# A change to a kernel

A Trainium2 kernel in raw Bass. Each change is traced through the code before it is run; then its result is given, and at the end why.

## The inputs

From the reference program:

~~~python
kernel_name = 'mk_decoder_preln_d1_seqx_r4_e64f81'
~~~

The reference program's inputs, by name, type and shape:

~~~text
x: float32 [8, 256, 512]
ctx_2048: float32 [8, 256, 512]
L0_attn_Wq: float32 [512, 512]
L0_attn_Wk: float32 [512, 128]
L0_attn_Wv: float32 [512, 128]
L0_attn_Wo: float32 [512, 512]
L0_xattn_ssm_kernel: float32 [32, 512]
L0_xattn_D: float32 [32]
L0_ffn_w_gate: float32 [2048, 512]
L0_ffn_w_up: float32 [2048, 512]
L0_ffn_w_down: float32 [512, 2048]
L0_ffn_subln_weight: float32 [2048]
~~~

## The kernel

This version passes the check below. Parts that the changes do not touch are left out, as marked.

~~~python
from contextlib import ExitStack
import concourse.bass as bass
from concourse import mybir
ALU = mybir.AluOpType
ACT = mybir.ActivationFunctionType
AX = mybir.AxisListType
BF16 = mybir.dt.bfloat16
F32 = mybir.dt.float32
F32R = mybir.dt.float32r
I32 = mybir.dt.int32
P = 128
B, T, C = 8, 256, 512
TT = T // P
CK = C // P
HKV, G, DH = 4, 4, 32
HQ = HKV * G
NV = TT * HKV
H2, HD = 32, 8
L = C
LB = L // P
PAIRS = HD * (HD + 1) // 2
WIDE = 64
CW = HD + HD // 2
SHIFTS = 3
EW = CW
KROW = 640
FF = 2048
NT = B * TT
WCH = 12
PIECES = WCH * FF // C
EARLY = 9
LN_EPS, RMS_EPS, SUB_EPS, Q_EPS = 1e-5, 1.1920929e-07, 1e-6, 1e-5
RSQRT_GUESS = float(0x5F3759DF)
MAGIC = 12582912.0
class Signal:
    def __init__(self, sem, per):
        self.sem, self.per = sem, per
    def at(self, turn, n):
        return turn * self.per + n
def wait(eng, signal, turn, n):
    eng.wait_ge(signal.sem, signal.at(turn, n))
def apart(eng):
    eng.nop(nofuse=True)
def some(n):
    return not isinstance(n, int) or n > 0
def spread(ap, n):
    return ap[:, :, None].broadcast_to([ap.shape[0], ap.shape[1], n])
def attention(nc, ctx, m, x, xt, ctxt, wq, wv, wo, ssm, dskip, wall, krows):
    def sb(name, shape, dt=F32):
        return ctx.enter_context(nc.sbuf_tensor(name, shape, dt))
    def sig(name, per=1):
        return Signal(ctx.enter_context(nc.semaphore(name)), per)
    NH = HKV + HQ
    wq_s, wv_s, wo_s = sb("wq_s", [P, CK, C]), sb("wv_s", [P, CK, P]), sb("wo_s", [P, CK, C])
    stats, mv = sb("stats", [P, TT, 6]), sb("mv", [P, TT, 2])
    ev1 = sb("ev1", [P, TT])
# ... lines 57 to 61 left out
    rqk = sb("rqk", [P, TT, NH])
# ... lines 63 to 74 left out
    half = sb("half", [P, TT])
# ... lines 76 to 78 left out
    SB, MB, OB, TB = m.ps[:, 0:2, :], m.ps[:, 2:4, :], m.ps[:, 4:6, :], m.ps[:, 6:8, :]
    norms = TB[:, 1, :].rearrange("p (a t n) -> p a t n", t=TT, n=P // 2)
    ssq, ve2, gr, nt = (norms[:, a, :, 0:NH] for a in range(4))
# ... lines 82 to 85 left out
    c_wqsum, c_wvsum, c_wq, c_wv = (sig(n) for n in ("c_wqsum", "c_wvsum", "c_wq", "c_wv"))
# ... lines 87 to 89 left out
    s_bn1, s_mv1, s_ve1, s_ev1, s_rs1 = sig("s_bn1", 2), sig("s_mv1", 2), sig("s_ve1"), sig("s_ev1"), sig("s_rs1")
    s_q, s_v, s_ps = sig("s_q", 2), sig("s_v"), sig("s_ps", 2 * HKV)
    s_sq, s_vn, s_khi, s_klo = sig("s_sq", 3), sig("s_vn"), sig("s_khi"), sig("s_klo")
    s_ssq, s_ve2, s_nr, s_qn, s_ks = sig("s_ssq", 2), sig("s_ve2"), sig("s_nr", 11), sig("s_qn", 2), sig("s_ks")
    s_qt, s_qhi, s_qlo, s_kt, s_kx = sig("s_qt", 2), sig("s_qhi", 2), sig("s_qlo", 2), sig("s_kt", 2), sig("s_kx", 2)
    s_sc, s_e, s_vo, s_den, s_pv = sig("s_sc", 16), sig("s_e", 16), sig("s_vo"), sig("s_den", 2), sig("s_pv", 2)
# ... lines 96 to 102 left out
    def score(n):
        return n // 2 % HKV, n % 2, n // (2 * HKV)
    block = ctx.enter_context(nc.Block())
    @block.sync
    def _(sp):
        def next_rows(i):
            wait(sp, s_q, i, 2)
            sp.dma_start(xt_s, xt[bass.ds(i + 1, 1)].rearrange("o p k t -> (o p) k t")).then_inc(d_xt.sem, 16)
        def spread_q(i):
            wait(sp, s_qhi, i, 2)
            wait(sp, s_qlo, i, 2)
            for kv in range(HKV):
                for row in range(4):
                    sp.dma_start(qx[row * DH:(row + 1) * DH, kv, :], qpart[row % 2][kv * DH:(kv + 1) * DH, :]
                                 ).then_inc(d_qx[kv].sem, 16)
        x_in = x.rearrange("b (t p) c -> p b t c", p=P)
        x_all = m.x.rearrange("p (t b) c -> p b t c", t=TT)
        sp.dma_start(xt_first, xt[0]).then_inc(d_xt0.sem, 16)
        sp.dma_start(wv_s[:], wv.rearrange("(k p) n -> p k n", p=P)).then_inc(d_wv.sem, 16)
        sp.dma_start(wq_s[:], wq.rearrange("(k p) n -> p k n", p=P)).then_inc(d_wq.sem, 16)
        sp.dma_start(x_all[:, 0], x_in[:, 0]).then_inc(d_x0.sem, 16)
        sp.dma_start(xt_s, xt[1]).then_inc(d_xt.sem, 16)
# ... lines 125 to 159 left out
    def _(pe):
        def column_sums(bank, w, done):
            for k in range(CK):
                mm = pe.matmul(bank, m.ones[:], w[:, k, :], start=(k == 0), stop=(k == CK - 1))
            mm.then_inc(done.sem, 1)
        def v(i, t, rows=xt_s):
            if t == 0 and rows is xt_s:
                wait(pe, d_xt, i - 1, 16)
                wait(pe, s_qhi, i - 1, 1)
                wait(pe, s_qlo, i - 1, 1)
            for k in range(CK):
                mm = pe.matmul(TB[:, 0, t * P:(t + 1) * P], rows[:, k, t * P:(t + 1) * P], wv_s[:, k, :],
                               start=(k == 0), stop=(k == CK - 1))
            if t == TT - 1:
                mm.then_inc(s_v.sem, 1)
        def q(i, t, k, rows=xt_s):
            mm = pe.matmul(MB[:, t, :], rows[:, k, t * P:(t + 1) * P], wq_s[:, k, :],
                           start=(k == 0), stop=(k == CK - 1))
            if k == CK - 1:
                mm.then_inc(s_q.sem, 1)
        def q_transpose(i, after=True):
            wait(pe, s_klo, i, 1)
            for t in range(TT):
                wait(pe, s_qn, i, t + 1)
                if after and t == 0:
                    wait(pe, s_q2e, i - 2, 1)
                for k in range(CK):
                    mm = pe.transpose(TB[:, t, k * P:(k + 1) * P], qn[:, t, k * P:(k + 1) * P], m.ident[:])
                mm.then_inc(s_qt.sem, 1)
        def k_transpose(i):
            for kv in range(HKV):
                for t in range(TT):
                    mm = pe.transpose(MB[:, kv // 2, (kv % 2 * TT + t) * P:(kv % 2 * TT + t + 1) * P],
                                      kparts[:, t * HKV + kv, :, :, :].rearrange("p a b d -> p (a b d)"), m.ident[:])
                if kv % 2 == 1:
                    mm.then_inc(s_kt.sem, 1)
        def scores(i, n):
            kv, s, gp = score(n)
            if n < 2 * HKV and s == 0:
                wait(pe, d_qx[kv], i, 4 * 16)
            if n in (0, HKV):
                wait(pe, s_kx, i, kv // 2 + 1)
            if n >= 2:
                wait(pe, s_e, i, n - 1)
            pe.matmul(SB[:, n % 2, :], kx[:, kv, s * P:(s + 1) * P].bitcast(F32R),
                      qx[:, kv, gp * C:(gp + 1) * C].bitcast(F32R), start=True, stop=True).then_inc(s_sc.sem, 1)
        def q2_transpose(i, t, has_next=True):
            wait(pe, s_xn2, i, t + 1)
            if has_next and t == 0:
                wait(pe, s_klo, i + 2, 1)
            elif has_next:
                wait(pe, s_qlo, i + 2, 2)
            else:
                wait(pe, s_q2e, i - 1, t + 1)
            for k in range(CK):
                mm = pe.transpose(TB[:, t, k * P:(k + 1) * P], xn2[:, t, k * P:(k + 1) * P], m.ident[:])
            mm.then_inc(s_q2t.sem, 1)
        def sum_weights(i, gp, has_prev):
            wait(pe, s_ps, i, HKV * (gp + 1))
            if gp == 0 and has_prev:
                wait(pe, s_x1, i - 1, 2)
            for kv in range(HKV):
                mm = pe.matmul(weight_bank[gp][kv * DH:(kv + 1) * DH, :], m.ones[:, 0:DH], pts[:, (gp * HKV + kv) % 6, :],
                               start=True, stop=True)
            mm.then_inc(s_den.sem, 1)
        def sum_values(i, gp, s, has_prev):
            if s == 0:
                wait(pe, s_e, i, 2 * HKV * (gp + 1))
            if s == 0 and gp == 0:
                wait(pe, s_vo, i, 1)
                if has_prev:
                    wait(pe, s_x1, i - 1, 1)
            for kv in range(HKV):
                mm = pe.matmul(value_bank[gp][kv * DH:(kv + 1) * DH, :], vo[:, s, kv * DH:(kv + 1) * DH],
                               pt[:, s, kv, gp * C:(gp + 1) * C], start=(s == 0), stop=(s == TT - 1))
            if s == TT - 1:
                mm.then_inc(s_pv.sem, 1)
        def project(i, k):
            wait(pe, s_y, i, max(k, 1))
            for t in range(TT):
                mm = pe.matmul(OB[:, t, :], yt[:, k, t * P:(t + 1) * P], wo_s[:, k, :],
                               start=(k == 0), stop=(k == CK - 1))
                if k == CK - 1:
                    mm.then_inc(s_wo.sem, 1)
        def turn(i, has_prev=True, has_next=True):
            scores(i, 0)
            scores(i, 1)
            for t in range(TT):
                if has_next:
                    v(i + 1, t)
                scores(i, 2 + t)
            for n in range(TT * CK):
                if has_next:
                    q(i + 1, n // CK, n % CK)
                if n == 6:
                    sum_weights(i, 0, has_prev)
                scores(i, 4 + n)
            scores(i, 12)
            sum_values(i, 0, 0, has_prev)
            scores(i, 13)
            sum_values(i, 0, 1, has_prev)
            scores(i, 14)
            if has_prev:
                q2_transpose(i - 1, 0, has_next)
            scores(i, 15)
            for s in range(TT):
                sum_values(i, 1, s, has_prev)
            sum_weights(i, 1, has_prev)
            if has_next:
                q_transpose(i + 1, after=has_prev)
            if not has_prev:
                pe.wait_ge(d_wo.sem, 16)
            for k in range(2):
                project(i, k)
            if has_next:
                k_transpose(i + 1)
            else:
                pe.wait_ge(c_sum.sem, 1)
                pe.matmul(MB[:, 0, 0:3], m.ones[:], wsum[:], start=True, stop=True).then_inc(c_tot.sem, 1)
            if has_prev:
                q2_transpose(i - 1, 1, has_next)
            for k in range(2, CK):
                project(i, k)
        pe.wait_ge(c_ones.sem, 1)
        pe.wait_ge(d_xt0.sem, 16)
        column_sums(OB[:, 0, 0:T], xt_first, c_xsum)
        pe.wait_ge(d_wv.sem, 16)
        pe.wait_ge(c_xc.sem, CK)
        for t in range(TT):
            v(0, t, rows=xt_first)
        pe.wait_ge(d_wq.sem, 16)
        for n in range(TT * CK):
            q(0, n // CK, n % CK, rows=xt_first)
        column_sums(SB[:, 1, 0:P], wv_s, c_wvsum)
        column_sums(SB[:, 0, :], wq_s, c_wqsum)
        pe.wait_ge(c_ident.sem, 2)
        q_transpose(0, after=False)
        k_transpose(0)
        pe.wait_ge(c_wv.sem, 1)
        pe.wait_ge(c_wq.sem, CK)
        turn(0, has_prev=False)
        with pe.Fori(1, B - 2) as i:
            turn(i)
        turn(B - 2)
        turn(B - 1, has_next=False)
        pe.wait_ge(m.d_toep[0].sem, 16)
        pe.wait_ge(m.s_kv.sem, 1)
        pe.wait_ge(c_mean.sem, 1)
        convolutions(pe, m, 0).then_inc(m.s_conv.sem, 1)
        for t in range(TT):
            wait(pe, s_q2e, B - 2, t + 1)
            q2_transpose(B - 1, t, has_next=False)
    @block.scalar
    def _(act):
        v = TB[:, 0, 0:TT * P]
        def k_square(i):
            wait(act, s_v, i, 1)
            act.activation(sq[:, :, 0:P], v.rearrange("p (t n) -> p t n", t=TT), ACT.Square).then_inc(s_sq.sem, 1)
        def k_high(i):
            act.copy(kparts[:, :, 0, :, :].bitcast(F32R),
                     v.rearrange("p (n d) -> p n d", d=DH)[:, :, None, :].broadcast_to([P, NV, 2, DH])
                     ).then_inc(s_khi.sem, 1)
        def v_copy(i, first=False):
            if not first:
                wait(act, s_vo, i - 1, 1)
            act.copy(vn.rearrange("p t n -> p (t n)"), v).then_inc(s_vn.sem, 1)
        def q_square(i, t):
            wait(act, s_q, i, t + 1)
            act.activation(sq[:, t, P:P + C], MB[:, t, :], ACT.Square).then_inc(s_sq.sem, 1)
        def qk_out(i, sums=False):
            def q_high(t):
                wait(act, s_qt, i, t + 1)
                act.copy(qpart[0].rearrange("p (g t) -> p g t", g=G)[:, :, t * P:(t + 1) * P].bitcast(F32R),
                         TB[:, t, :].rearrange("p (k t) -> p k t", k=CK)).then_inc(s_qhi.sem, 1)
            q_high(0)
            q_high(1)
# ... lines 336 to 341 left out
        def exponential(i, n):
            kv, s, gp = score(n)
            if n == 0:
                wait(act, s_ks, i, 1)
            wait(act, s_sc, i, n + 1)
            c = s * HKV + kv
            act.activation(pt[:, s, kv, gp * C:(gp + 1) * C], SB[:, n % 2, :],
                           ACT.Exp, scale=kscale[:, c:c + 1]).then_inc(s_e.sem, 1)
        def q2_out(i, t):
            wait(act, s_q2t, i, t + 1)
            act.copy(m.qo.rearrange("p l b n -> p l (b n)")[:, :, bass.ds(i * T + t * P, P)],
                     TB[:, t, :].rearrange("p (k t) -> p k t", k=CK)).then_inc(s_q2e.sem, 1)
        def project(i, has_prev):
            for t in range(TT):
                wait(act, s_wo, i, t + 1)
                if t == 0 and has_prev:
                    wait(act, s_sso, i - 1, 2)
                elif t == 1:
                    wait(act, s_sso, i, 1)
                act.activation(osq, OB[:, t, :], ACT.Square, accum_out=sso[:, t:t + 1]
                               ).then_inc(s_sso.sem, 1)
        def weight_sums(i, r):
            act.wait_ge(d_ws[r].sem, i * 16)
            act.activation(wst[:, r, :], wst[:, r, :], ACT.Abs,
                           accum_out=m.wabs[:, bass.ds((i - 1) * 2 + r, 1)]).then_inc(s_abs.sem, 1)
        def turn(i, has_prev=True, has_next=True):
            for n in range(3):
                exponential(i, n)
            if has_next:
                if has_prev:
                    wait(act, s_sso, i - 1, 2)
                k_square(i + 1)
            exponential(i, 3)
            if has_next:
                k_high(i + 1)
            exponential(i, 4)
            if has_next:
                v_copy(i + 1)
            for n in range(5, 8):
                exponential(i, n)
            if has_next:
                q_square(i + 1, 0)
            for n in range(8, 11):
                exponential(i, n)
            if has_next:
                q_square(i + 1, 1)
            for n in range(11, 16):
                exponential(i, n)
            if has_prev:
                q2_out(i - 1, 0)
            if has_next and has_prev:
                weight_sums(i, 0)
            if has_next:
                qk_out(i + 1, sums=has_prev)
            if has_prev:
                q2_out(i - 1, 1)
            project(i, has_prev)
# ... lines 399 to 404 left out
        turn(0, has_prev=False)
        with act.Fori(1, B - 2) as i:
            turn(i)
        turn(B - 2)
        turn(B - 1, has_next=False)
        for t in range(TT):
            q2_out(B - 1, t)
    @block.vector
    def _(dve):
        def row(i, t):
            return m.x[:, bass.ds(t * B + i, 1), :].rearrange("p o c -> p (o c)")
        def layer_norm_stats(i, stats, mv, ve, bn, agg, var):
            apart(dve)
            for t in range(TT):
                nc.vector.bn_stats(stats[:, t, :], row(i, t)).then_inc(bn.sem, 1)
            for t in range(TT):
                wait(dve, bn, i, t + 1)
                apart(dve)
                nc.vector.bn_aggr(mv[:, t, :], stats[:, t, :]).then_inc(agg.sem, 1)
            wait(dve, agg, i, 2)
            nc.vector.tensor_scalar(ve[:], mv[:, :, 1], LN_EPS, None, ALU.add).then_inc(var.sem, 1)
        def rows_var(i, first=False):
            if not first:
                wait(dve, s_rs1, i - 1, 1)
            layer_norm_stats(i, stats, mv, ve1, s_bn1, s_mv1, s_ve1)
            nc.vector.tensor_scalar(ev1[:], mv[:, :, 1], LN_EPS, RMS_EPS, ALU.add, ALU.mult).then_inc(s_ev1.sem, 1)
        def centre(w, sums, summed, done):
            dve.wait_ge(summed.sem, 1)
            nc.vector.scalar_tensor_tensor(w, sums, -1.0 / C, w, ALU.mult, ALU.add).then_inc(done.sem, 1)
        def k_low(i):
            wait(dve, s_khi, i, 1)
            wait(dve, s_vn, i, 1)
            nc.vector.tensor_tensor(kparts[:, :, 1, :, :].bitcast(F32R),
                                    TB[:, 0, 0:TT * P].rearrange("p (n d) -> p n d", d=DH)[:, :, None, :]
                                    .broadcast_to([P, NV, 2, DH]),
                                    kparts[:, :, 0, :, :], ALU.subtract).then_inc(s_klo.sem, 1)
        def qk_sums(i, t, after=False):
            wait(dve, s_sq, i, t + 2)
            if after:
                wait(dve, s_q2e, i - 3, 2)
            nc.vector.tensor_reduce(ssq[:, t, :], sq[:, t, :].rearrange("p (n d) -> p n d", d=DH),
                                    AX.X, ALU.add).then_inc(s_ssq.sem, 1)
        def qk_norms(i):
            wait(dve, s_ssq, i, 2)
            wait(dve, s_ev1, i, 1)
            nc.vector.scalar_tensor_tensor(ve2, ssq, 1.0 / DH, spread(ev1[:], NH), ALU.mult, ALU.add
                                           ).then_inc(s_ve2.sem, 1)
            wait(dve, s_ve2, i, 1)
            nc.vector.tensor_scalar(nt.bitcast(I32), ve2.bitcast(I32), 1, None, ALU.logical_shift_right
                                    ).then_inc(s_nr.sem, 1)
            wait(dve, s_nr, i, 1)
            nc.vector.tensor_scalar(rqk[:].bitcast(I32), nt.bitcast(I32), -1.0, RSQRT_GUESS, ALU.mult, ALU.add
                                    ).then_inc(s_nr.sem, 1)
            for k in range(3):
                wait(dve, s_nr, i, 3 * k + 2)
                nc.vector.tensor_tensor(gr, ve2, rqk[:], ALU.mult).then_inc(s_nr.sem, 1)
                wait(dve, s_nr, i, 3 * k + 3)
                nc.vector.scalar_tensor_tensor(nt, gr, -0.5, rqk[:], ALU.mult, ALU.mult).then_inc(s_nr.sem, 1)
                wait(dve, s_nr, i, 3 * k + 4)
                nc.vector.scalar_tensor_tensor(rqk[:], nt, 1.5, rqk[:], ALU.add, ALU.mult).then_inc(s_nr.sem, 1)
        def q_normalise(i):
            wait(dve, s_nr, i, 11)
            for t in range(TT):
                nc.vector.tensor_tensor(qn[:, t, :].rearrange("p (h d) -> p h d", d=DH),
                                        MB[:, t, :].rearrange("p (h d) -> p h d", d=DH),
                                        spread(rqk[:, t, HKV:NH], DH), ALU.mult
                                        ).then_inc(s_qn.sem, 1)
        def k_scales(i, first=False):
            if not first:
                wait(dve, s_e, i - 1, 16)
            nc.vector.tensor_scalar(kscale.rearrange("p (t k) -> p t k", t=TT), rqk[:, :, 0:HKV], 1.0, None, ALU.mult).then_inc(s_ks.sem, 1)
        def q_low(i):
            for t in range(TT):
                low, high = (qp.rearrange("p (g t) -> p g t", g=G)[:, :, t * P:(t + 1) * P]
                             for qp in (qpart[1], qpart[0]))
                wait(dve, s_qhi, i, t + 1)
                nc.vector.tensor_tensor(low.bitcast(F32R), TB[:, t, :].rearrange("p (k t) -> p k t", k=CK), high,
                                        ALU.subtract).then_inc(s_qlo.sem, 1)
        y = yt.rearrange("p g t -> p (g t)")
        pieces = ((0, 0, C), (1, 0, C // 2), (1, C // 2, C))
        def invert_sums(i, n):
            gp, a, b = pieces[n]
            wait(dve, s_den, i, gp + 1)
            nc.vector.reciprocal(y[:, gp * C + a:gp * C + b], weight_bank[gp][:, a:b]).then_inc(s_rd.sem, 1)
        def outputs(i, n):
            gp, a, b = pieces[n]
            wait(dve, s_pv, i, gp + 1)
            wait(dve, s_rd, i, n + 1)
            nc.vector.tensor_tensor(y[:, gp * C + a:gp * C + b], value_bank[gp][:, a:b], y[:, gp * C + a:gp * C + b],
                                    ALU.mult).then_inc(s_y.sem, 1)
        def residual(i):
            wait(dve, s_sso, i, 2)
            nc.vector.tensor_scalar(ve3[:], sso[:], 1.0 / C, RMS_EPS, ALU.mult, ALU.add).then_inc(s_ve3.sem, 1)
            wait(dve, s_ro, i, 1)
            for t in range(TT):
                nc.vector.scalar_tensor_tensor(row(i, t), OB[:, t, :], ro[:, t:t + 1], row(i, t),
                                               ALU.mult, ALU.add).then_inc(s_x1.sem, 1)
            wait(dve, s_x1, i, 2)
            layer_norm_stats(i, stats2, mv2, ve4, s_bn2, s_mv2, s_ve4)
        def residual_norm(i):
            wait(dve, s_rs4, i, 1)
            for t in range(TT):
                nc.vector.tensor_scalar(xn2[:, t, :], row(i, t), mv2[:, t, 0:1], rs4[:, t:t + 1],
                                        ALU.subtract, ALU.mult).then_inc(s_xn2.sem, 1)
        def weight_sums():
            dve.wait_ge(s_abs.sem, WCH)
            nc.vector.tensor_reduce(wsum[:], m.wabs.rearrange("p (w k) -> p w k", w=3), AX.X, ALU.add
                                    ).then_inc(c_sum.sem, 1)
        def weight_means():
            dve.wait_ge(c_tot.sem, 1)
            nc.vector.tensor_scalar(m.wmean[:], MB[:, 0, 0:3], 1.0 / (FF * C), Q_EPS, ALU.mult, ALU.max
                                    ).then_inc(c_mean.sem, 1)
            dve.wait_ge(c_mean.sem, 1)
            nc.vector.reciprocal(wrec[:], m.wmean[:]).then_inc(c_scale.sem, 1)
            dve.wait_ge(c_scale.sem, 1)
            nc.vector.tensor_copy(m.wscale.rearrange("p (w k) -> p w k", w=3), spread(wrec[:], PIECES // 3))
        def turn(i, has_prev=True, has_next=True, more=True, older=True):
            if has_prev:
                residual(i - 1)
            if has_next:
                k_low(i + 1)
            if has_prev:
                residual_norm(i - 1)
            if has_next:
                qk_sums(i + 1, 0, after=older)
                invert_sums(i, 0)
                qk_sums(i + 1, 1)
                qk_norms(i + 1)
                q_normalise(i + 1)
            else:
                weight_sums()
                invert_sums(i, 0)
            outputs(i, 0)
            if has_next:
                q_low(i + 1)
            for n in (1, 2):
                invert_sums(i, n)
                outputs(i, n)
            if has_next:
                k_scales(i + 1)
            else:
                weight_means()
            if more:
                rows_var(i + 2)
        nc.vector.memset(half[:], -0.5).then_inc(c_half.sem, 1)
        nc.vector.memset(m.ones[:], 1.0).then_inc(c_ones.sem, 1)
        nc.vector.memset(m.magic[:, 0:1], MAGIC).then_inc(c_ones.sem, 1)
        nc.vector.memset(m.magic[:, 1:2], -MAGIC).then_inc(c_ones.sem, 1)
        nc.vector.memset(kp[:, 0:P - 1], 0.0).then_inc(c_pad.sem, 1)
        nc.vector.memset(kp[:, P - 1 + L:KROW], 0.0).then_inc(c_pad.sem, 1)
        for k in range(CK):
            centre(xt_first[:, k, :], OB[:, 0, 0:T], c_xsum, c_xc)
        dve.wait_ge(d_x0.sem, 16)
        rows_var(0, first=True)
        k_low(0)
        for t in range(TT):
            qk_sums(0, t)
        qk_norms(0)
        q_normalise(0)
        k_scales(0, first=True)
        q_low(0)
        centre(wv_s[:], SB[:, 1:2, 0:P].broadcast_to([P, CK, P]), c_wvsum, c_wv)
        for k in range(CK):
            centre(wq_s[:, k, :], SB[:, 0, :], c_wqsum, c_wq)
        dve.wait_ge(d_x1.sem, 16)
        rows_var(1)
        dve.wait_ge(d_k.sem, 32)
        nc.vector.tensor_tensor(kp[:, P - 1:P], kp[:, P - 1:P], dk[:], ALU.add).then_inc(c_kp.sem, 1)
        dve.wait_ge(d_x.sem, TT * 16)
        turn(0, has_prev=False, older=False)
        turn(1, older=False)
        with dve.Fori(2, B - 2) as i:
            turn(i)
        turn(B - 2, more=False)
        turn(B - 1, has_next=False, more=False)
        residual(B - 1)
        residual_norm(B - 1)
    @block.gpsimd
    def _(pool):
        def power(out, var, signal_in, signal_out, i):
            wait(pool, signal_in, i, 1)
            nc.gpsimd.tensor_tensor(out[:], var[:], half[:], ALU.pow).then_inc(signal_out.sem, 1)
        def values(i, first=False):
            wait(pool, s_vn, i, 1)
            if not first:
                wait(pool, s_pv, i - 1, 2)
            wait(pool, s_rs1, i, 1)
            apart(pool)
            nc.gpsimd.tensor_tensor(vo[:], vn[:], spread(rs1[:], P), ALU.mult).then_inc(s_vo.sem, 1)
        def add_weights(i, n, has_prev):
            gp, kv = n // HKV, n % HKV
            wait(pool, s_e, i, 2 * (n + 1))
            if n == 6:
                wait(pool, s_den, i, 1)
            elif n == 0 and has_prev:
                wait(pool, s_den, i - 1, 2)
            nc.gpsimd.tensor_tensor(pts[:, n % 6, :], pt[:, 0, kv, gp * C:(gp + 1) * C],
                                    pt[:, 1, kv, gp * C:(gp + 1) * C], ALU.add).then_inc(s_ps.sem, 1)
        def turn(i, has_prev=True, has_next=True):
            if has_prev:
                power(ro, ve3, s_ve3, s_ro, i - 1)
            add_weights(i, 0, has_prev)
            if has_prev:
                power(rs4, ve4, s_ve4, s_rs4, i - 1)
            for n in range(1, 2 * HKV):
                add_weights(i, n, has_prev)
            if has_next:
                power(rs1, ve1, s_ve1, s_rs1, i + 1)
                values(i + 1)
        nc.gpsimd.memset(m.ident[:], 0.0).then_inc(c_ident.sem, 1)
        pool.wait_ge(c_ident.sem, 1)
        nc.gpsimd.affine_select(out=m.ident[:], in_=m.ident[:], compare_op=ALU.not_equal, fill=1.0, base=0,
                                pattern=[[-1, P]], channel_multiplier=1).then_inc(c_ident.sem, 1)
        pool.wait_ge(c_half.sem, 1)
        power(rs1, ve1, s_ve1, s_rs1, 0)
        values(0, first=True)
        turn(0, has_prev=False)
        with pool.Fori(1, B - 2) as i:
            turn(i)
        turn(B - 2)
        turn(B - 1, has_next=False)
        wait(pool, s_sc, B - 1, 16)
        for r in range(2):
            pool.wait_ge(m.d_ctx[r].sem, 16)
            context_products(nc, m, r, 0).then_inc(m.s_kv.sem, 1)
        power(ro, ve3, s_ve3, s_ro, B - 1)
        power(rs4, ve4, s_ve4, s_rs4, B - 1)
def load_toeplitz(eng, m, krows, h, r):
    eng.dma_start(m.toep[r][:], bass.AP(krows.tensor, h * KROW, [[1, P], [1, L]])).then_inc(m.d_toep[r].sem, 16)
def load_context(eng, m, ctxt, h, r):
    eng.dma_start(m.ctx[r].rearrange("p n d -> p (n d)"), ctxt[bass.ds(h, 1)].rearrange("o p n -> (o p) n")
                  ).then_inc(m.d_ctx[r].sem, 16)
def window(t, at, *dims):
    return bass.AP(t.tensor, t.offset + at, [t.ap[0], *[list(d) for d in dims]])
def context_products(nc, m, r, first):
    c, kv = m.ctx[r][:], m.kv[r].rearrange("p l (b s) -> p (l b) s", s=PAIRS)
    n = HD // 2 - first
    whole = nc.gpsimd.tensor_tensor(window(kv, first, (PAIRS, LB * B), (1, n), (HD // 2, HD)),
                                    window(c, 0, (CW, LB * B), (0, n), (1, HD)),
                                    window(c, first, (CW, LB * B), (1, n), (1, HD)), ALU.mult)
    if first == 0:
        whole.then_inc(m.s_sq.sem, 1)
    return nc.gpsimd.tensor_tensor(kv[:, :, HD * HD // 2:PAIRS], c[:, :, 0:HD // 2], c[:, :, HD // 2:HD], ALU.mult)
def convolutions(pe, m, r, blocks=range(LB)):
    for lb in blocks:
        for d in range(lb + 1):
            mm = pe.matmul(m.ps[:, LB * r + lb, :].rearrange("p (b s) -> p b s", s=WIDE)[:, :, 0:PAIRS],
                           m.toep[r][:, d * P:(d + 1) * P],
                           m.kv[r][:, lb - d, :].rearrange("p (b s) -> p b s", s=PAIRS),
                           start=(d == 0), stop=(d == lb))
    return mm
def convolve(nc, ctx, m, ctxt, wall, krows):
    def sb(name, shape, dt=F32):
        return ctx.enter_context(nc.sbuf_tensor(name, shape, dt))
    def sig(name, per=1):
        return Signal(ctx.enter_context(nc.semaphore(name)), per)
    NB = LB * B
# ... lines 662 to 672 left out
    PR, H = H2 // 2, HD // 2
    def sums(r):
        return m.ps[:, LB * r:LB * (r + 1), :].rearrange("p l (b s) -> p (l b) s", s=WIDE)
    def multiply(dve, h, r):
        dve.wait_ge(s_ys.sem, h + 1)
        dve.wait_ge(s_qd.sem, h + 1)
        y, q = sums(r), qd[r][:]
        nc.vector.tensor_tensor(z[r][:, :, :, 0:H],
                                y[:, :, 0:H * HD].rearrange("p n (j d) -> p n j d", d=H),
                                window(q, 0, (2 * HD, NB), (1, HD), (1, H)), ALU.mult)
        nc.vector.tensor_tensor(z[r][:, :, :, H].rearrange("p n (a j) -> p n a j", j=H),
                                y[:, :, H * HD:PAIRS][:, :, None, :].broadcast_to([P, NB, 2, H]),
                                window(q, H, (2 * HD, NB), (H, 2), (1, H)), ALU.mult).then_inc(s_z1.sem, 1)
    def add_up(dve, h, r):
        dve.wait_ge(s_z1.sem, h + 1)
        dve.wait_ge(s_z2.sem, h + 1)
        apart(dve)
        nc.vector.tensor_reduce(qo[:, :, bass.ds(h * HD, HD)], z[r][:], AX.X, ALU.add).then_inc(s_red.sem, 1)
    def sync(sp):
        def toeplitz(i, r):
            sp.wait_ge(m.s_conv.sem, 2 * i + r - 1)
            load_toeplitz(sp, m, krows, 2 * i + r, r)
        def context(i, r):
            sp.wait_ge(m.s_kv.sem, 2 * i + r - 1)
            sp.wait_ge(s_sq.sem, 2 * i + r - 1)
            load_context(sp, m, ctxt, 2 * i + r, r)
        def weights(i, s, first=False):
            if not first:
                sp.wait_ge(s_tern.sem, 3 * i + s - 2)
            sp.dma_start(wst[:, s, :], wall[bass.ds(3 * i + s, 1)].rearrange("o p n -> (o p) n")
                         ).then_inc(d_wc[s].sem, 16)
        def turn(i):
            toeplitz(i, 0)
            context(i + 1, 0)
            toeplitz(i, 1)
            weights(i, 0)
            weights(i, 1)
            context(i + 1, 1)
            weights(i, 2)
# ... lines 712 to 715 left out
        return turn, toeplitz, weights
    def gpsimd(pool):
        def multiply_shifted(h, r, first=False):
            pool.wait_ge(s_ys.sem, h + 1)
            pool.wait_ge(s_qd.sem, h + 1)
            if not first:
                pool.wait_ge(s_red.sem, h - 1)
            nc.gpsimd.tensor_tensor(z[r][:, :, :, HD - SHIFTS:HD].rearrange("p n j s -> p n s j"),
                                    window(ys[r][:], SHIFTS - 1, (SHIFTS * EW, NB), (EW - 1, SHIFTS), (1, HD)),
                                    window(qd[r][:], HD - 1, (2 * HD, NB), (-1, SHIFTS), (1, HD)), ALU.mult
                                    ).then_inc(s_z2.sem, 1)
        def turn(i, r, first=False):
            h = 2 * i + r
            pool.wait_ge(m.s_conv.sem, h - 1)
            pool.wait_ge(m.d_ctx[r].sem, 16 * (i + 1))
            context_products(nc, m, r, 1).then_inc(m.s_kv.sem, 1)
            multiply_shifted(h - 2, r, first)
# ... lines 733 to 739 left out
        def ready(h, r, heads_loaded):
            pe.wait_ge(m.d_toep[r].sem, heads_loaded * 16)
            pe.wait_ge(m.s_kv.sem, h + 1)
            pe.wait_ge(s_sq.sem, h + 1)
        def conv(i, r):
            pe.wait_ge(s_z1.sem, 2 * i + r - 1)
            ready(2 * i + r, r, i + 1)
            convolutions(pe, m, r).then_inc(m.s_conv.sem, 1)
# ... lines 748 to 754 left out
        def empty(h, r, first=False):
            act.wait_ge(m.s_conv.sem, h + 1)
            if not first:
                act.wait_ge(s_z2.sem, h - 1)
            y = sums(r)[:, :, 0:H * HD].rearrange("p n (i d) -> p n d i", d=H)[:, :, 1:H, :]
            act.copy(ys[r][:, :, :, SHIFTS:SHIFTS + HD], y)
            act.copy(ys[r][:, :, :, 0:SHIFTS], y[:, :, :, HD - SHIFTS:HD]).then_inc(s_ys.sem, 1)
        def squares(h, r, loads):
            act.wait_ge(m.d_ctx[r].sem, loads * 16)
            act.activation(window(m.kv[r].rearrange("p l n -> p (l n)"), 0, (PAIRS, NB), (H, HD)),
                           m.ctx[r][:, :, 0:HD], ACT.Square).then_inc(s_sq.sem, 1)
        def double(h, r, first=False):
            if not first:
                act.wait_ge(s_z1.sem, h - 1)
                act.wait_ge(s_z2.sem, h - 1)
            act.copy(qd[r][:], qo[:, :, bass.ds(h * HD, HD)][:, :, None, :].broadcast_to([P, NB, 2, HD])
                     ).then_inc(s_qd.sem, 1)
        def ternary(i, s):
            n = 3 * i + s
            act.wait_ge(d_wc[s].sem, (i + 1) * 16)
            apart(act)
            act.activation(wst[:, s, :], wst[:, s, :], ACT.Identity, bias=m.magic[:, 0:1],
                           scale=m.wscale[:, bass.ds(n, 1)]).then_inc(s_rnd.sem, 1)
            act.wait_ge(s_rnd.sem, n + 1)
            apart(act)
            act.activation(wt[:, bass.ds(n, 1), :].rearrange("p o n -> p (o n)"),
                           wst[:, s, :], ACT.Sign, bias=m.magic[:, 1:2]).then_inc(s_tern.sem, 1)
        def turn(i, first=False):
            for r in range(2):
                empty(2 * i + r, r, first)
                squares(2 * i + r + 2, r, i + 2)
                ternary(i, 2 * r)
                double(2 * i + r + 2, r)
                if r == 0:
                    ternary(i, 1)
        for r in range(2):
            double(r, r, first=True)
        turn(0, first=True)
# ... lines 793 to 799 left out
    def vector(dve):
        multiply(dve, 0, 0)
        multiply(dve, 1, 1)
        add_up(dve, 0, 0)
        with dve.Fori(1, EARLY) as i:
            for r in range(2):
                dve.wait_ge(s_red.sem, 2 * i + r - 1)
                multiply(dve, 2 * i + r, r)
                add_up(dve, 2 * i + r - 1, 1 - r)
    return sync, tensor, scalar, vector, gpsimd, multiply, add_up
def ffn(nc, ctx, m, g, out, multiply, add_up):
    def sb(name, shape, dt=F32):
        return ctx.enter_context(nc.sbuf_tensor(name, shape, dt))
    def two(name, shape, dt=F32):
        return [sb(f"{name}{r}", shape, dt) for r in range(2)]
    def sig(name, per=1):
        return Signal(ctx.enter_context(nc.semaphore("f_" + name)), per)
    IC = FF // C
    FK = FF // P
# ... lines 819 to 823 left out
    half, w3 = sb("fhalf", [P, 1]), sb("w3", [P, 1])
# ... lines 825 to 842 left out
    GB, UB, TB, DB = m.ps[:, 0:2, :], m.ps[:, 2:4, :], m.ps[:, 4, :], m.ps[:, 7, :]
    xn = m.ps[:, 5, :]
    HEAD_TURNED = (20, 25)
# ... lines 846 to 860 left out
    def schedule(turn, fori):
        turn(0, 0, after=False, last=False, more=False)
        turn(1, 1, last=False)
        turn(2, 0, pair=1, final_first=False)
        turn(3, 1, pair=1)
        turn(4, 0, pair=2)
        turn(5, 1, pair=2, stores=1)
        with fori(3, NT // 2 - 1) as i:
            for r in range(2):
                turn(2 * i + r, r, pair=i, stores=i - 2 + r)
        turn(NT - 2, 0, pair=NT // 2 - 1, stores=NT // 2 - 3, rows=False)
        turn(NT - 1, 1, pair=NT // 2 - 1, stores=NT // 2 - 2, rows=False, more=False)
    def gain_at(n):
        return m.wst[:, (n + IC - 1) % IC, :]
    def sync(sp, conv_turn, toeplitz, weights):
        def gain(n):
            sp.dma_start(gain_at(n), g[n * C:(n + 1) * C].rearrange("(o n) -> o n", o=1).broadcast_to([P, C])
                         ).then_inc(d_g[n].sem, 16)
        def place(t, half=0):
            sp.dma_start(conv_part[:], qo[:, :, bass.ds(t * T - half * (B * T - P), P)]).then_inc(d_place.sem, 16)
        def place_next(t, half=0):
            wait(sp, s_turned, t - 1, 1)
            place(t, half)
        def store(t, r, half=0):
            wait(sp, s_fin, t, 1)
            sp.dma_start(outv[bass.ds(t * TT - half * (NT - 1), 1)].rearrange("o p c -> (o p) c"), ot[r][:]
                         ).then_inc(d_o[r].sem, 16)
        def turn_act(t, r):
            wait(sp, s_a8, t, 1)
            apart(sp)
            sp.dma_start(act8t[r][:], act8[r], transpose=True).then_inc(d_a8t[r].sem, 16)
        def turn_rows(t, r, first=False):
            if not first:
                wait(sp, s_u, t - 2, IC)
                apart(sp)
            wait(sp, s_xq, t, 1)
            apart(sp)
            sp.dma_start(xqt[r][:], xq[r][:], transpose=True).then_inc(d_xqt[r].sem, 16)
# ... lines 899 to 952 left out
        def turn_conv_part(t, part=conv_part, bank=TB):
            if part is conv_part:
                wait(pe, d_place, t - 2, 16)
                wait(pe, s_x2, t - 1, 1)
            for k in range(LB):
                mm = pe.transpose(bank[:, k * P:(k + 1) * P], part[:, k, :], m.ident[:])
            mm.then_inc(s_turned.sem, 1)
        def down(t, r, turned, first=False):
            pe.wait_ge(d_a8t[r].sem, turned * 16)
            if first:
                pe.wait_ge(m.s_tern.sem, PIECES)
            else:
                wait(pe, s_fin, t - 1, 1)
            for k in range(FK):
                mm = pe.matmul(DB, act8t[r][:, k, :], down_w[:, k, :], start=(k == 0), stop=(k == FK - 1))
            mm.then_inc(s_dn.sem, 1)
        def turn(t, r, after=True, last=True, rows=True, more=True, pair=0, stores=0, final_first=True):
            pe.wait_ge(d_xqt[r].sem, (pair + 1) * 16)
            for n in range(IC):
                if n >= 2:
                    wait(pe, s_a, t, n - 1)
                elif after:
                    wait(pe, s_a, t - 1, n + 3)
                for bank, wt, s in ((GB, gate_w, s_g), (UB, up_w, s_u)):
                    for k in range(CK):
                        mm = pe.matmul(bank[:, n % 2, :], xqt[r][:, k, :], wt[:, k, n * C:(n + 1) * C],
                                       start=(k == 0), stop=(k == CK - 1))
                    mm.then_inc(s.sem, 1)
                if n == (0 if after else 1) and rows:
                    if not after:
                        pe.wait_ge(m.s_z1.sem, H2)
                    turn_conv_part(t + 2)
            if last:
                down(t - 2, r, pair, first=not final_first)
# ... lines 987 to 1004 left out
        def relu(t, n):
            wait(act, s_g, t, n + 1)
            act.activation(rl[n % 2][:], GB[:, n % 2, :], ACT.Relu).then_inc(s_rl.sem, 1)
            wait(act, s_rl, t, n + 1)
            act.activation(r2[n % 2][:], rl[n % 2][:], ACT.Square).then_inc(s_r2.sem, 1)
        def square(t, n, after=True):
            wait(act, s_a, t, n + 1)
            if n >= 1:
                wait(act, s_as, t, n)
            elif after:
                wait(act, s_as, t - 1, IC)
                wait(act, s_sm, t - 1, 1)
            act.activation(asq[:], a[n % 2][:], ACT.Square, accum_out=ss[:, n:n + 1]).then_inc(s_as.sem, 1)
        def rows_scaled(t):
            wait(act, s_s127, t, 1)
            wait(act, s_xq, t - 1, 1)
            act.activation(xq32, xn, ACT.Identity, bias=m.magic[:, 0:1], scale=s127[:]).then_inc(s_x32.sem, 1)
        def quantise(t, r):
            wait(act, s_qs, t, 1)
            act.activation(act32, act_w[r], ACT.Identity, bias=m.magic[:, 0:1], scale=qs[:]).then_inc(s_a32.sem, 1)
        def turn(t, r, after=True, last=True, rows=True, more=True, pair=0, stores=0, final_first=True):
            relu(t, 0)
            if after and not last:
                rows_scaled(t + 1)
            if after:
                square(t - 1, 3)
            relu(t, 1)
            if more and last:
                rows_scaled(t + 1)
            if not after:
                square(t, 0, after)
                ternary(H2 // 2 - 1, 2)
            relu(t, 2)
            if after:
                square(t, 0)
            square(t, 1)
            relu(t, 3)
            if after:
                quantise(t - 1, 1 - r)
            square(t, 2)
# ... lines 1045 to 1047 left out
    def vector(dve):
        def row(t):
            return m.x[:, bass.ds(t, 1), :].rearrange("p o c -> p (o c)")
        def rows_x2(t, bank=TB):
            wait(dve, s_turned, t, 1)
            nc.vector.tensor_tensor(row(t), bank, row(t), ALU.add).then_inc(s_x2.sem, 1)
        def rows_stats(t):
            wait(dve, s_x2, t, 1)
            apart(dve)
            nc.vector.bn_stats(st[:], row(t)).then_inc(s_bn.sem, 1)
        def rows_mean(t):
            wait(dve, s_bn, t, 1)
            apart(dve)
            nc.vector.bn_aggr(mv[:], st[:]).then_inc(s_mv.sem, 1)
        def rows_var(t):
            wait(dve, s_mv, t, 1)
            nc.vector.tensor_scalar(ve[:], mv[:, 1:2], LN_EPS, None, ALU.add).then_inc(s_ve.sem, 1)
        def rows_norm(t, to=xn):
            wait(dve, s_rs, t, 1)
            if to is xn:
                wait(dve, s_x32, t - 1, 1)
            elif t == 1:
                wait(dve, s_xq, t - 1, 1)
            nc.vector.tensor_scalar(to, row(t), mv[:, 0:1], rs[:], ALU.subtract, ALU.mult).then_inc(s_xn.sem, 1)
        def rows_greatest(t, of=xn):
            wait(dve, s_xn, t, 1)
            nc.vector.tensor_reduce(mx[:], of, AX.X, ALU.max, apply_absolute_value=True).then_inc(s_mx.sem, 1)
        def rows_scale(t):
            wait(dve, s_mx, t, 1)
            nc.vector.tensor_scalar(cl[:], mx[:], Q_EPS, None, ALU.max).then_inc(s_cl.sem, 1)
            wait(dve, s_cl, t, 1)
            nc.vector.reciprocal(rc[:], cl[:]).then_inc(s_rc.sem, 1)
            nc.vector.tensor_scalar(cx[:], cl[:], 1.0 / 127.0, None, ALU.mult).then_inc(s_cx.sem, 1)
            wait(dve, s_rc, t, 1)
            nc.vector.tensor_scalar(s127[:], rc[:], 127.0, None, ALU.mult).then_inc(s_s127.sem, 1)
            wait(dve, s_cx, t, 1)
            nc.vector.tensor_scalar(cx2[:], cx[:], cx[:], w3[:], ALU.mult, ALU.mult).then_inc(s_cx2.sem, 1)
            wait(dve, s_cx2, t, 1)
            nc.vector.tensor_scalar(cf_all[:, bass.ds(t, 1)], cx2[:], cx[:], None, ALU.mult).then_inc(s_cf.sem, 1)
        def first_rows_int(t):
            wait(dve, s_s127, t, 1)
            wait(dve, s_mx, t, 1)
            nc.vector.tensor_scalar(xq32, xq32, s127[:], MAGIC, ALU.mult, ALU.add).then_inc(s_x32.sem, 1)
            wait(dve, s_x32, t, 1)
            nc.vector.tensor_scalar(xq[t][:], xq32, -MAGIC, None, ALU.add).then_inc(s_xq.sem, 1)
        def first_rows(t, step):
            if step == 0:
# ... lines 1095 to 1104 left out
            elif step == 4:
                first_rows_int(t)
        def first_turn():
            chunk(0, 0, False)
            chunk(0, 1, False)
            rows_x2(2)
            rows_stats(2)
            rows_mean(2)
            rows_var(2)
            greatest(0, 0, 0)
            chunk(0, 2)
            rows_norm(2)
            chunk(0, 3)
            rows_greatest(2)
            rows_scale(2)
        def chunk(t, n, after=True):
            wait(dve, s_r2, t, n + 1)
            wait(dve, s_u, t, n + 1)
            if n >= 2 or after:
                tp, np_ = (t, n - 1) if n >= 2 else (t - 1, n - 1 + IC)
                wait(dve, s_as, tp, np_)
                wait(dve, s_w, tp, np_)
            nc.vector.tensor_tensor(a[n % 2][:], UB[:, n % 2, :], r2[n % 2][:], ALU.mult).then_inc(s_a.sem, 1)
        def greatest(t, n, r):
            wait(dve, s_w, t, n + 1)
            nc.vector.tensor_reduce(mb4[:, n:n + 1], act_w[r][:, n * C:(n + 1) * C], AX.X, ALU.max,
                                    apply_absolute_value=True).then_inc(s_mb4.sem, 1)
        def scale(t, r):
            cf = cf_all[:, bass.ds(t, 1)]
            wait(dve, s_as, t, IC)
            nc.vector.tensor_reduce(sm[:], ss[:], AX.X, ALU.add).then_inc(s_sm.sem, 1)
            nc.vector.tensor_scalar(cc[:], cf, cf, 1.0 / FF, ALU.mult, ALU.mult).then_inc(s_cc.sem, 1)
            wait(dve, s_cc, t, 1)
            wait(dve, s_sm, t, 1)
            nc.vector.tensor_scalar(var[:], sm[:], cc[:], SUB_EPS, ALU.mult, ALU.add).then_inc(s_var.sem, 1)
            wait(dve, s_mb4, t, IC)
            nc.vector.tensor_reduce(mb[:], mb4[:], AX.X, ALU.max).then_inc(s_mb.sem, 1)
# ... lines 1142 to 1154 left out
        def final(t, r, stores):
            wait(dve, s_dn, t, 1)
            wait(dve, s_fd, t, 1)
            if some(stores):
                dve.wait_ge(d_o[r].sem, stores * 16)
            nc.vector.scalar_tensor_tensor(ot[r][:], DB, fd[r][:], row(t), ALU.mult, ALU.add).then_inc(s_fin.sem, 1)
        def turn(t, r, after=True, last=True, rows=True, more=True, pair=0, stores=0, final_first=True):
            if not after:
                first_turn()
                return
            chunk(t, 0)
            if not last:
                greatest(t - 1, 1, 1 - r)
                greatest(t - 1, 2, 1 - r)
            if last and final_first:
                final(t - 3, 1 - r, stores)
            if rows:
                rows_x2(t + 2)
            greatest(t - 1, 3, 1 - r)
            if rows:
                rows_stats(t + 2)
            chunk(t, 1)
            if not last:
                add_up(dve, H2 - 2, 0)
            scale(t - 1, 1 - r)
            if rows:
                rows_mean(t + 2)
                rows_var(t + 2)
            wait(dve, s_mb, t - 1, 1)
            greatest(t, 0, r)
            scale_b(t - 1, 1 - r)
            chunk(t, 2)
            greatest(t, 1, r)
            if rows:
                rows_norm(t + 2)
            chunk(t, 3)
            if last and not final_first:
                add_up(dve, H2 - 1, 1)
            if rows:
                rows_greatest(t + 2)
                rows_scale(t + 2)
            greatest(t, 2, r)
        nc.vector.memset(half[:], -0.5).then_inc(c_half.sem, 1)
        nc.vector.tensor_scalar(w3[:], m.wmean[:, 0:1], m.wmean[:, 0:1], m.wmean[:, 1:2], ALU.mult, ALU.mult
                                ).then_inc(c_w3.sem, 1)
# ... lines 1200 to 1213 left out
        for t in (NT - 2, NT - 1):
            final(t, t % 2, NT // 2 - 1)
    def gpsimd(pool, conv_turn, multiply_shifted):
        def power(out, var, ready, done, t):
            wait(pool, ready, t, 1)
            nc.gpsimd.tensor_tensor(out[:], var[:], half[:], ALU.pow).then_inc(done.sem, 1)
        def weigh(t, n, r):
            wait(pool, s_a, t, n + 1)
            nc.gpsimd.tensor_tensor(act_w[r][:, n * C:(n + 1) * C], a[n % 2][:], gain_at(n), ALU.mult
                                    ).then_inc(s_w.sem, 1)
        def integers(t, r, after=True):
            wait(pool, s_a32, t, 1)
            if after:
                wait(pool, s_dn, t - 2, 1)
            apart(pool)
            nc.gpsimd.tensor_scalar(act8[r][:], act32, 1.0, -MAGIC, ALU.mult, ALU.add).then_inc(s_a8.sem, 1)
        def rows_integers(t, r, stored):
            wait(pool, s_x32, t, 1)
            if some(stored):
                pool.wait_ge(d_xqt[r].sem, stored * 16)
            apart(pool)
            nc.gpsimd.tensor_scalar(xq[r][:], xq32, 1.0, -MAGIC, ALU.mult, ALU.add).then_inc(s_xq.sem, 1)
        def turn(t, r, after=True, last=True, rows=True, more=True, pair=0, stores=0, final_first=True):
            if not after:
                for n in range(IC):
                    pool.wait_ge(d_g[n].sem, 16)
                    weigh(t, n, r)
                    if n == 0:
                        power(rs, ve, s_ve, s_rs, t + 2)
                return
            if not last:
                rows_integers(t + 1, 1 - r, pair + r)
            weigh(t, 0, r)
            weigh(t, 1, r)
            power(r4, var, s_var, s_r4, t - 1)
            if more and last:
                rows_integers(t + 1, 1 - r, pair + r)
            if rows:
                power(rs, ve, s_ve, s_rs, t + 2)
            weigh(t, 2, r)
            weigh(t, 3, r)
            if after:
                integers(t - 1, 1 - r, after=last and final_first)
# ... lines 1257 to 1270 left out
def decoder_layer(nc, x, xt, ctxt, wq, wv, wo, ssm, dskip, wall, g, out):
    krows = nc.dram_tensor("krows", (H2, KROW), F32, kind="Internal").ap()
    with ExitStack() as ctx:
        def sb(name, shape, dt=F32):
            return ctx.enter_context(nc.sbuf_tensor(name, shape, dt))
# ... lines 1276 to 1282 left out
        m.ps = ctx.enter_context(nc.psum_tensor("ps", [P, 8, 512], F32))
# ... lines 1284 to 1286 left out
        m.d_ctx = [Signal(ctx.enter_context(nc.semaphore(f"d_ctx{r}")), 16) for r in range(2)]
        m.d_toep = [Signal(ctx.enter_context(nc.semaphore(f"d_toep{r}")), 16) for r in range(2)]
        m.s_kv, m.s_sq, m.s_conv = (Signal(ctx.enter_context(nc.semaphore(n)), 1) for n in ("s_kv", "s_csq", "s_conv"))
        with ExitStack() as stage:
            m.wst = stage.enter_context(nc.sbuf_tensor("wst", [P, 2, FF], F32))
# ... lines 1292 to 1299 left out
        def _(sp):
            ffn_sync(sp, *conv_sync(sp))
        @block.tensor
        def _(pe):
            ffn_tensor(pe, *conv_tensor(pe))
        @block.scalar
        def _(act):
            ffn_scalar(act, conv_scalar(act))
        @block.vector
        def _(dve):
            conv_vector(dve)
            ffn_vector(dve)
        @block.gpsimd
        def _(pool):
            ffn_gpsimd(pool, *conv_gpsimd(pool))
def kernel(**inputs):
# ... lines 1316 to 1334 left out
    aps = [nc.dram_tensor(f"in_{k}", v.shape, mybir.dt.from_np(v.dtype), kind="ExternalInput").ap()
           for k, v in arrays.items()]
    out = nc.dram_tensor("out_y", (B, T, C), F32, kind="ExternalOutput").ap()
# ... lines 1338 to 1341 left out
~~~

## The check

Each version is built for the chip and then run in the instruction-level simulator with its race detector on. The run must end, and the outputs must be finite and agree with the reference within bounds. A version can fail by a data race, a semaphore race, a deadlock, NaN or inf, wrong values, a read of memory that it has not written, or a refusal by the build. The simulator fills memory that was never written with NaN and refuses most reads of bytes that still belong to an earlier tile.

## Change 1, to the kernel above

~~~diff
--- before.py
+++ after.py
@@ -241,6 +241,19 @@
                                start=(k == 0), stop=(k == CK - 1))
                 if k == CK - 1:
                     mm.then_inc(s_wo.sem, 1)
+        def first_turn():
+            for t in range(TT):
+                v(1, t)
+            scores(0, 0)
+            scores(0, 1)
+            pe.wait_ge(c_wq.sem, CK)
+            for n in range(TT * CK):
+                q(1, n // CK, n % CK)
+                scores(0, 2 + n)
+            scores(0, 10)
+            sum_weights(0, 0, False)
+            scores(0, 11)
+            second_half(0, has_prev=False)
         def turn(i, has_prev=True, has_next=True):
             scores(i, 0)
             scores(i, 1)
@@ -254,6 +267,8 @@
                 if n == 6:
                     sum_weights(i, 0, has_prev)
                 scores(i, 4 + n)
+            second_half(i, has_prev, has_next)
+        def second_half(i, has_prev=True, has_next=True):
             scores(i, 12)
             sum_values(i, 0, 0, has_prev)
             scores(i, 13)
@@ -284,20 +299,19 @@
         pe.wait_ge(d_xt0.sem, 16)
         column_sums(OB[:, 0, 0:T], xt_first, c_xsum)
         pe.wait_ge(d_wv.sem, 16)
+        column_sums(SB[:, 1, 0:P], wv_s, c_wvsum)
         pe.wait_ge(c_xc.sem, CK)
         for t in range(TT):
             v(0, t, rows=xt_first)
         pe.wait_ge(d_wq.sem, 16)
         for n in range(TT * CK):
             q(0, n // CK, n % CK, rows=xt_first)
-        column_sums(SB[:, 1, 0:P], wv_s, c_wvsum)
-        column_sums(SB[:, 0, :], wq_s, c_wqsum)
+        column_sums(OB[:, 1, :], wq_s, c_wqsum)
         pe.wait_ge(c_ident.sem, 2)
         q_transpose(0, after=False)
         k_transpose(0)
         pe.wait_ge(c_wv.sem, 1)
-        pe.wait_ge(c_wq.sem, CK)
-        turn(0, has_prev=False)
+        first_turn()
         with pe.Fori(1, B - 2) as i:
             turn(i)
         turn(B - 2)
@@ -444,6 +458,11 @@
                 wait(dve, s_q2e, i - 3, 2)
             nc.vector.tensor_reduce(ssq[:, t, :], sq[:, t, :].rearrange("p (n d) -> p n d", d=DH),
                                     AX.X, ALU.add).then_inc(s_ssq.sem, 1)
+        def first_variances():
+            wait(dve, s_ssq, 0, 2)
+            wait(dve, s_ev1, 0, 1)
+            nc.vector.scalar_tensor_tensor(rqk[:], ssq, 1.0 / DH, spread(ev1[:], NH), ALU.mult, ALU.add
+                                           ).then_inc(s_ve2.sem, 1)
         def qk_norms(i):
             wait(dve, s_ssq, i, 2)
             wait(dve, s_ev1, i, 1)
@@ -557,15 +576,15 @@
         dve.wait_ge(d_x0.sem, 16)
         rows_var(0, first=True)
         k_low(0)
+        centre(wv_s[:], SB[:, 1:2, 0:P].broadcast_to([P, CK, P]), c_wvsum, c_wv)
         for t in range(TT):
             qk_sums(0, t)
-        qk_norms(0)
+        first_variances()
         q_normalise(0)
         k_scales(0, first=True)
         q_low(0)
-        centre(wv_s[:], SB[:, 1:2, 0:P].broadcast_to([P, CK, P]), c_wvsum, c_wv)
         for k in range(CK):
-            centre(wq_s[:, k, :], SB[:, 0, :], c_wqsum, c_wq)
+            centre(wq_s[:, k, :], OB[:, 1, :], c_wqsum, c_wq)
         dve.wait_ge(d_x1.sem, 16)
         rows_var(1)
         dve.wait_ge(d_k.sem, 32)
@@ -618,6 +637,8 @@
         pool.wait_ge(c_half.sem, 1)
         power(rs1, ve1, s_ve1, s_rs1, 0)
         values(0, first=True)
+        wait(pool, s_ve2, 0, 1)
+        nc.gpsimd.tensor_tensor(rqk[:], rqk[:], spread(half[:], NH), ALU.pow).then_inc(s_nr.sem, 11)
         turn(0, has_prev=False)
         with pool.Fori(1, B - 2) as i:
             turn(i)
~~~

### Trace

1. Hunks in order.
 - PE `first_turn`: `v(1,t)` to TB[:,0] (PSUM bank 6), scores to SB (banks 0,1), `q(1,..)` to MB (banks 2,3), `sum_weights(0,0)`; the `c_wq` wait moves inside.
 - PE `turn` is split at `scores(i, 12)` into `second_half`.
 - PE prologue: wv sums go ahead of `v(0,..)`, still in SB[:,1,0:P]; wq sums move to OB[:,1,:] (bank 5); `first_turn()` replaces `turn(0)`.
 - DVE: `first_variances` writes `rqk` and increments `s_ve2`.
 - DVE prologue: `centre(wv_s)` moves up after `k_low(0)`; `qk_norms(0)` is replaced; the wq centre reads OB[:,1,:].
 - Pool: waits `s_ve2`, raises `rqk` to `half` in place, `s_nr` += 11.

2. Early wv sums. Formerly `column_sums(SB[:, 1, 0:P], wv_s, c_wvsum)` followed `v(0,..)`, so `c_wvsum` also proved that the v(0) matmuls had read `wv_s`. Now it fires before them. Can `centre(wv_s[:], ...)` overwrite `wv_s` under v(0)? DVE reaches it after `k_low(0)`, which waits `s_khi` >= 1 and `s_vn` >= 1. Those come from ACT's `k_high` and `v_copy`; they read the product of v(0), and `k_square` carries `wait(act, s_v, i, 1)`. The ACT prologue is left out; in the printed turn `k_square` precedes both. `s_v` sits on the last v(0) matmul, and the Trainium skill states that matmuls start and complete in program order, so the whole v(0) has read its weights. The order is transitive; closed. v(0) still uses raw weights on centred rows, as before.

3. wv sums and bank 1. The write needs `ones` and `d_wv`, both waited. DVE reads bank 1 after `c_wvsum`. The next writer is `scores(0,1)`, which stands behind `pe.wait_ge(c_wv.sem, 1)`, incremented by that very DVE instruction. No PE write to bank 1 lies between. Closed.

4. wq sums in OB[:,1,:]. 512 fp32 columns fill exactly bank 5. The xsum bank is OB[:,0], bank 4, already drained by `c_xc` >= 4. DVE reads bank 5 four times, the last bringing `c_wq` to 4. The next printed direct OB writer is `project`, in `second_half`, after `pe.wait_ge(c_wq.sem, CK)`. The definitions of `weight_bank` and `value_bank` are left out; all their first writes, `sum_weights(0,0)` included, come later than that wait in PE order, so whichever banks they are, bank 5 is free. Bank 0 no longer holds wq sums, so `scores(0,0)` does not need `c_wq`. `q(1,..)`, which reads centred `wq_s`, comes after the wait. The raw `q(0)` reads precede the wq sums whose `c_wqsum` guards the centre. Closed.

5. `v(1,t)` ahead of all scores. Its waits are `d_xt` at turn 0, `s_qhi` >= 1 and `s_qlo` >= 1. Bank 6 holds the q transposes for t=0; ACT's `q_high(0)` and DVE's first `q_low` read them, and each is awaited. Their t=1 reads are in bank 7, another bank. `v(1,1)` writes columns 128 to 255 of bank 6 only after the t=0 group has ended. Centred `wv_s` is covered by `c_wv`. None of these waits depends on a score: DVE reaches `q_low(0)` before any turn, and ACT's q_high(0) follows `s_qt`, which PE issued earlier. No cycle.

6. `q(1,..)` moved earlier against the score index. MB banks 2 and 3 hold `k_transpose(0)`, drained with `s_kx` 1 and 2 (those lines are left out). q n=0..3 writes bank 2 after `scores(0,0)` waited `s_kx` >= 1. q n=4..7 writes bank 3. By hand: q0,s2,q1,s3,q2,s4,q3,s5,q4. `scores(0,4)` has kv=2 and waits `s_kx` >= 2, two places before q4. Both banks are free in time. In the ordinary turn s4 follows q0, also ahead of q4. The MB reads of `q_normalise(0)` precede `q_transpose(0)` through `s_qn`.

7. Score sequence and cycles. Scores issued: 0,1, then 2..9, 10, `sum_weights`, 11, then 12..15 in `second_half`; sixteen, each once. `scores(n)` waits `s_e` >= n-1. ACT runs exponentials 0..2, `k_square(1)` (s_v given by v(1), before all scores), 3, `k_high`, 4, `v_copy`, 5..7, `q_square(1,0)`: needs q3, issued before s5. After 8..10, `q_square(1,1)` needs q7, issued before s9. `sum_weights(0,0)` after s10 waits `s_ps` >= 4; Pool's add n=3 needs `s_e` >= 8, obtainable. Pool's n=6 then needs `s_den` 1, given there, before anything depends on it. DVE's `invert_sums(0,0)` receives the same increment; the later order in `second_half` is unchanged. No cycle.

8. Overwrites of shared buffers by ACT in turn 0. `k_high(1)` overwrites `kparts` after exponential 3, which waits `s_sc` 4; those scores lie behind `k_transpose(0)` on PE. `k_square(1)` overwrites `sq` after exponential 2, and DVE's `qk_sums(0)` reads lead to `s_ve2`, `s_nr`, `s_qn`, `q_transpose` and then scores. The new Pool link keeps that chain whole.

9. `first_variances`. It waits `s_ssq` 2 and `s_ev1` 1, the first two waits of `qk_norms`. Operands: one PSUM input `ssq` [128,2,20], one SBUF broadcast, output `rqk` [128,2,20] in SBUF; one PSUM tensor input is legal. `s_ve2` becomes 1; `qk_norms(1)` waits 2, so the count matches. `ve2`, `gr` and `nt` go unwritten in turn 0, and no turn-0 instruction reads them, because `qk_norms(0)` is gone.

10. Pool power. Can GpSimd take these operands? `rqk`, `half` are SBUF, avoiding its PSUM prohibition; that is why the variance is written to `rqk` and not `ve2`. The input was written by DVE and `wait(pool, s_ve2, 0, 1)` orders it. `half` holds -0.5 and `c_half` was waited. The in-place elementwise access is on each core's own partitions. The result is var^-0.5 with var >= LN_EPS*RMS_EPS > 0, the quantity the three Newton steps approach, so values remain within rounding.

11. The increment of 11. `s_nr` has period 11; `q_normalise(0)` waits 11, met only by the Pool instruction. Could DVE's own turn-1 increments meet an earlier wait or Pool's meet a later one? DVE issues its first `s_nr` increment after passing the 11 wait, giving 12 for `wait(dve, s_nr, 1, 1)`. So the two sources are ordered. The Trainium skill states a rule of 1 for compute semaphores; `then_inc` takes a count argument, and refusal of 11 by the builder is not shown. This stays a small residual risk.

12. Pool position and `rqk` reuse. Pool does `values(0)` (needs `s_vn`, `s_rs1`) before the new wait; DVE does not wait on `s_vo` before `first_variances`, and ACT's squares need only `s_v`, `s_q`. No cycle. `qk_norms(1)` rewrites `rqk` after DVE's own reads and after the 11 wait. `k_scales(0)` is behind the same wait.

13. Weighing. The riskiest new access is the earlier write of `wv_s`, closed by `wait(dve, s_khi, i, 1)` with `s_v` behind it; next is q(1) into MB, closed by the `s_kx` waits. Bank moves and counts agree. What remains is the increment of 11 and the left-out ACT prologue. The forecast is a pass.

Verdict before the run: it passes the check (chance of passing: 86 in 100).

### Result

The version passed the check. It also gave the right result on a Trainium2 chip.

## Why change 1 passed

A near version failed with a data race:

~~~text
PsumBankConflict: PSUM bank conflict (core 0): PE WRITE(ps) and the earlier DVE READ(ps) both use PSUM bank 0, partitions 0-31, and nothing orders them: the earlier instruction is DVE instruction #30 and engine PE is only synchronized with DVE instructions through #26.
[cut]
~~~

From that version to this one:

~~~diff
--- before.py
+++ after.py
@@ -307,5 +307,5 @@
         for n in range(TT * CK):
             q(0, n // CK, n % CK, rows=xt_first)
-        column_sums(SB[:, 0, :], wq_s, c_wqsum)
+        column_sums(OB[:, 1, :], wq_s, c_wqsum)
         pe.wait_ge(c_ident.sem, 2)
         q_transpose(0, after=False)
@@ -585,5 +585,5 @@
         q_low(0)
         for k in range(CK):
-            centre(wq_s[:, k, :], SB[:, 0, :], c_wqsum, c_wq)
+            centre(wq_s[:, k, :], OB[:, 1, :], c_wqsum, c_wq)
         dve.wait_ge(d_x1.sem, 16)
         rows_var(1)
~~~

The easiest place to break is PSUM bank 0. Change 1 lets PE run `v(1, t)`, `scores(0, 0)` and `scores(0, 1)` before `pe.wait_ge(c_wq.sem, CK)`. `scores(0, 0)` writes `SB[:, 0, :]`, which is bank 0. In the near version `column_sums(SB[:, 0, :], wq_s, c_wqsum)` left the wq sums there, and DVE read them in `centre(wq_s[:, k, :], SB[:, 0, :], c_wqsum, c_wq)`, which it issues after `q_low(0)`. The waits PE meets before that score reach only earlier DVE work (`c_wv`, `s_qlo`), so nothing orders the score after the centring.

The message reports this: a PE write against DVE read #30 in bank 0, with PE synchronized only through #26. It names no source lines. The pair is likely `scores(0, 0)` and a wq `centre`, since the next even score already follows the `c_wq` wait.

In the passing version the sums and their reads use `OB[:, 1, :]`, bank 5. PE's later `q(1, ...)`, `sum_weights` and `project` all follow the `c_wq` wait. Before change 1, bank 0 was safe because that wait preceded `turn(0, has_prev=False)`.

The deciding rule, that any two engines' accesses to one bank and quadrant must be ordered, comes from the message and the Trainium skill's PSUM page. The near version on a chip: not run.

The trace in hindsight. The forecast was right. Step 4 decided it: "Bank 0 no longer holds wq sums, so `scores(0,0)` does not need `c_wq`".

Step 6 is false in "two places before q4": the order s4, q3, s5, q4 puts s4 three places before. Step 9 is false in "go unwritten in turn 0, and no turn-0 instruction reads them": DVE's `turn(0, ...)` calls `qk_norms(i + 1)`, which writes and then reads `ve2`, `nt` and `gr`. Neither changes the outcome.

Step 13 ranked `wv_s` and the q(1) writes as riskiest; the near run points to bank 0. Steps 2, 4 and 6 touch left-out lines: the ACT prologue, the bank definitions and the `s_kx` producers. The result settles step 11's doubt: the build took `then_inc(s_nr.sem, 11)`, and the chip run was right too.

To carry over. When a wait is moved later past some matmuls, check which PSUM banks those matmuls write against the banks that the wait's producer still reads; either move the data to another bank or quadrant, or keep that wait, or another wait or barrier that covers those reads, before the first such write.
